# A change to a kernel

A Trainium2 kernel in raw Bass. Each change is traced through the code before it is run; then its result is given, and at the end why.

## The inputs

The reference program's inputs, by name, type and shape:

~~~text
L0_attn_x: float32 [16, 512, 256]
L0_attn_w_qkv: float32 [768, 256]
L0_attn_b_qkv: float32 [768]
L0_attn_w_proj: float32 [256, 256]
L0_attn_b_proj: float32 [256]
L0_attn_pos_independent: float32 [64, 2]
L0_ffn_kernel: bfloat16 [256, 256]
L0_ffn_input_scale: float32 [1]
L0_ffn_kernel_scale: float32 [1]
L0_ffn_bias: bfloat16 [256]
~~~

## The kernel

This version passes the check below. Parts that the changes do not touch are left out, as marked.

~~~python
from contextlib import ExitStack
import numpy as np
import concourse.bass as bass
from concourse import mybir
P = 128
B, T, C = 16, 512, 256
H, HD = 16, 16
TT = T // P
CT = C // P
G = 4
HU = H // G
BASE = 2500
EPS = 1e-5
PRODS = 3
K_QK = PRODS * HD
K_SCORE = 2 * K_QK
K_ALL = K_SCORE + 2
SLOTS = 11
CHUNKS = 11
ROW = G * SLOTS
WJ = [T - P * j for j in range(TT)]
SLOT_PLAN = [(0, h, 1) for h in range(4)] + [(1, h, 1) for h in range(4)] + [(2, 0, 2), (2, 2, 2), (3, 0, 4)]
LAST_SLOT = [3, 7, 9, 10]
PE_MASKED = (0, 1)
CHUNK_PLAN = [(3, h, 1) for h in range(4)] + [(2, h, 1) for h in range(4)] + [(1, 0, 2), (1, 2, 2), (0, 0, 4)]
# ... lines 26 to 29 left out
PJ_AT = [(3, 3), (3, 6)]
MT_AT = [(0, 1), (1, 1), (2, 2), (3, 1)]
ACT_LAG = {"T": 0, "QK": 0, "FF": 0, "MT": 0}
DVE_LAG = {"V": 0, "T": 1, "QK": 1, "PJ": 0, "MT": 1}
# ... lines 34 to 40 stand in the diff
    ("V", V_AT), ("T", T_AT), ("QK", QK_AT), ("FF", FF_AT), ("PJ", PJ_AT), ("MT", MT_AT))
    for i, at in enumerate(ats)])]
MISC_BANK = {job: n % 2 for n, job in enumerate(ORDER)}
MASKED = -1.0e30
LEAST = -3.0e38
Q_HI, K_HI = slice(0, 2), slice(0, 3, 2)
Q_LO, K_LO = 2, 1
# ... lines 48 to 67 left out
def build(nc, x, w_qkv, b_qkv, w_proj, b_proj, pos, ffn_w, s_in, s_k, ffn_b, feat_q, feat_k, out):
    with ExitStack() as ctx:
        def sb(name, shape, dt):
            return ctx.enter_context(nc.sbuf_tensor(name, shape, dt))
        def ps(name, shape):
            return ctx.enter_context(nc.psum_tensor(name, shape, F32))
        def sem(name):
            return ctx.enter_context(nc.semaphore(name))
        STK = sb("stacks", [P, G, 2, HU, T], F32R)
# ... lines 77 to 79 left out
        XH = sb("xnT_hi", [P, CT, T], F32R)
        XL = sb("xnT_lo", [P, CT, T], F32R)
        QKP = sb("qk_parts", [P, 2, PRODS, 2, T], F32R)
# ... lines 83 to 85 left out
        DEN = sb("denominators", [P, T // 8], F32)
        RDEN = sb("denominators_inv", [P, T // 8], F32)
        AH = sb("attn_hi", [P, CT, T], F32R)
        AL = sb("attn_lo", [P, CT, T], F32R)
        XB = sb("xnT_bf16", [P, CT, T], BF16)
        QZ = sb("quant_work", [P, 2, CT, T], F32)
        QT, QM = QZ[:, 0], QZ[:, 1]
        QE = XN[:, :, :].rearrange("p t c -> p (t c)").rearrange("p (a n) -> p a n", n=T)
        XQ = sb("xq", [P, CT, T], BF16)
        Y1 = XB[:, :, :].rearrange("p a n -> p (a n)").rearrange("p (t c) -> p t c", c=C)
        MX = sb("row_max", [P, 2, HU, TT], F32)
        MTS = sb("neg_max_T", [HU * TT, 2, 2, P], F32R)
        ST6 = sb("bn_six", [P, TT, 6], F32)
        MV = sb("mean_var", [P, TT, 2], F32)
# ... lines 100 to 107 stand in the diff
        WL = sb("w_qkvT_lo", [P, CT, 3 * C], F32R)
        PH = sb("w_projT_hi", [P, CT, C], F32R)
        PL = sb("w_projT_lo", [P, CT, C], F32R)
        KQ = sb("ffn_w_q", [P, CT, C], BF16)
        IDF = sb("ident_f32", [P, P], F32)
        IDB = sb("ident_bf16", [P, P], BF16)
        CMT = sb("causal_mask_T", [P, P], BF16)
        CMQ = sb("causal_mask_q", [P, T], BF16)
        BQ = sb("b_qk", [P, 4], F32)
# ... lines 117 to 121 left out
        RB = QE
        slabs = PROBS[:, :].rearrange("p (s n) -> p s n", n=T)
        w_raw = slabs[:, 0:3, :].rearrange("p s n -> p (s n)").rearrange("p (m c) -> p m c", c=C)
        wp_raw = AS[:, 0, 0, :].rearrange("p (b c) -> p b c", c=C)
        fq_raw, fk_raw = AS[:, 1, 0, :], AS[:, 1, 1, :]
        kt, ke, km = QZ[:, 0, 0, :], QZ[:, 0, 1, :], QZ[:, 1, 0, :]
        kern_raw = XQ[:, 0, :].rearrange("p (a c) -> p a c", c=C)
        x_tail = X[:, 2:4, :, :].rearrange("p s t c -> p (s t c)")[:, 0:3 * T]
        fq_parts = slabs[:, 3:6, :].bitcast(F32R)
        fk_parts = [slabs[:, 6:9, :].bitcast(F32R), x_tail.rearrange("p (r n) -> p r n", n=T).bitcast(F32R)]
        SB_ = [ps(f"score_{i}", [P, 512]) for i in "abc"]
# ... lines 133 to 140 stand in the diff
        feat_raw = sem("features_loaded_raw")
        setup_T = sem("setup_transposed")
        setup_hi = sem("setup_hi_written")
        setup_lo = sem("setup_lo_written")
        setup_step = sem("setup_vector_steps")
# ... lines 146 to 152 left out
        mv_done = sem("mean_var_done")
        ve_done = sem("var_eps_done")
        nm_done = sem("neg_mean_done")
        rstd_done = sem("rstd_done")
        nmr_done = sem("neg_mean_rstd_done")
        xn_ready = sem("xn_ready")
        t_ready = sem("xnT_in_psum")
        xb_ready = sem("xnT_bf16_written")
        xh_ready = sem("xnT_hi_written")
        xl_ready = sem("xnT_lo_written")
        qk_ready = sem("qk_in_psum")
        qh_ready = sem("qk_hi_written")
        ql_ready = sem("qk_lo_written")
        stack_loaded = [sem(f"stack{g}_loaded") for g in range(G)]
# ... lines 167 to 173 left out
        exp_done = sem("exp_done")
        mask_done = sem("probs_masked")
        pv_done = sem("pv_done")
        ot_ready = sem("out_T_written")
        ot_stored = [sem(f"out_T{i}_regrouped") for i in range(2)]
        den_loaded = [sem(f"denominators{i}_regrouped") for i in range(2)]
# ... lines 180 to 185 stand in the diff
        v_ready = sem("v_in_psum")
        va_ready = sem("v_written")
        qt_done = sem("quant_t_done")
# ... lines 189 to 198 left out
        xy_ready = sem("x_plus_ffn")
        pj_ready = sem("proj_in_psum")
        out_ready = sem("out_written")
        out_stored = sem("out_stored")
        def probs(g, j):
            o = HU * (T * (g % 2) if j == 0 else T + sum(WJ[:j]))
            return PROBS[:, o:o + HU * WJ[j]].rearrange("p (h n) -> p h n", h=HU)
        def qk_part(m, part):
            at = ((Q_HI, Q_LO), (K_HI, K_LO))[m % 2][part]
# ... lines 208 to 213 stand in the diff
            for s, v in held:
                eng.wait_ge(s, v)
        recips = nc.dram_tensor("recips", (H, T), F32, kind="Internal").ap()
        def attn_row(b):
            return AS[:, bass.ds(b % 2, 1), :, :].rearrange("p o a n -> p (o a) n")
        def x_slot(b):
            return X[:, bass.ds(b % 4, 1), :, :].rearrange("p o t c -> p (o t) c")
        block = ctx.enter_context(nc.Block())
        @block.sync
        def _(sp):
            def load_x(b):
# ... lines 225 to 235 stand in the diff
                    sp.dma_start(STK[K_SCORE + part:K_SCORE + part + 1, g, 0, :, :].rearrange("o h n -> o (h n)").bitcast(F32),
                                 MTS[:, g % 2, part, :].bitcast(F32)).then_inc(max_loaded[g], 16)
            def regroup(b, g, early):
                if g == 0 and not early:
                    wait_alone(sp, (w_loaded, 16), (al_ready, b), (rc_ready, b), (ot_ready, 4 * b + g + 1))
# ... lines 241 to 243 left out
                sp.dma_start(attn_row(b)[r:r + HU * HD, g // 2, :], OT[0:P:2, :]).then_inc(ot_stored[g % 2], 16)
                sp.dma_start(DEN[32 * g:32 * g + 32, :], OT[1:P:2 * HD, :]).then_inc(den_loaded[g % 2], 16)
            def store_recips(b):
                wait_alone(sp, (w_loaded, 16), (rc_ready, b + 1), (rb_loaded, 32 * (b + 1)))
                sp.dma_start(recips.rearrange("h (e j) -> (h e) j", e=8), RDEN[:, :]).then_inc(rc_stored, 16)
            def spread_recips(b, last):
                if not last:
                    wait_alone(sp, (w_loaded, 16), (rc_stored, 16 * (b + 1)), (t_ready, 2 * (b + 3)))
# ... lines 252 to 267 stand in the diff
            sp.dma_start(BP[:, :], b_proj.partition_broadcast(P)).then_inc(small_loaded, 16)
            sp.dma_start(BF[:, :], ffn_b.partition_broadcast(P)).then_inc(small_loaded, 16)
            sp.dma_start(wp_raw, w_proj.rearrange("(m p) c -> p m c", p=P)).then_inc(small_loaded, 16)
            sp.dma_start(kern_raw, ffn_w.rearrange("(m p) c -> p m c", p=P)).then_inc(small_loaded, 16)
            sp.wait_ge(x_loaded, 16)
            load_x(1)
            def load_features(g):
                for h in range(HU * g, HU * g + HU):
                    r = 16 * (h % 8)
                    if g < 2:
                        sp.dma_start(STK[K_QK:K_SCORE, g, 0, h % HU, :].bitcast(F32),
                                     fq_parts[r:r + 16, :, :].bitcast(F32)).then_inc(feat_loaded[g], 16)
                    sp.dma_start(STK[K_QK:K_SCORE, g, 1, h % HU, :].bitcast(F32),
                                 fk_parts[h // 8][r:r + 16, :, :].bitcast(F32)).then_inc(feat_loaded[g], 16)
# ... lines 282 to 297 stand in the diff
                    if not first:
                        sp.wait_ge(out_stored, 16 * b)
                    else:
                        for g in (2, 3):
                            sp.wait_ge(feat_loaded[g], 16 * HU)
                    sp.wait_ge(x_loaded, 16 * (b + 2))
                    load_x(b + 2)
                if not first:
                    sp.wait_ge(st_ready, ROW * b)
# ... lines 307 to 324 left out
                if not last:
                    wait_alone(sp, (w_loaded, 16), (st_ready, ROW * b + 3 * SLOTS),
# ... lines 327 to 330 left out
                if not first:
                    sp.wait_ge(out_ready, 2 * (b + 1))
                    sp.dma_start(out[bass.ds(b - 1, 1), :, :].rearrange("o (t p) c -> p (o t) c", p=P),
                                 x_slot(b + 3)).then_inc(out_stored, 16)
            body(0, True, False, True)
            with sp.Fori(1, B - 2) as b:
# ... lines 337 to 349 stand in the diff
            bank_read = [None, None]
            def done(kind, i, b):
                return {"V": (va_ready, 2 * b + i + 1), "T": (xl_ready, 2 * b + i + 3),
                        "QK": (ql_ready, 4 * b + i + 5), "FF": (y1_ready, 2 * b + i + 1),
                        "PJ": (out_ready, 2 * b + i + 1), "MT": (mts_ready, 4 * b + i + 2)}[kind]
# ... lines 355 to 366 left out
            def job_T(b, ct):
                if ct == 0:
                    pe.wait_ge(xn_ready, TT * (b + 1))
                bank = misc("T", ct, b - 1)
                for t in range(TT):
                    last = nc.tensor.transpose(bank[:, P * t:P * t + P], XN[:, t, P * ct:P * ct + P], IDF[:, :])
                last.then_inc(t_ready, 1)
            def job_QK(b, m):
                col = P * [0, 2, 1, 3][m]
                if m == 0:
                    pe.wait_ge(xl_ready, 2 * (b + 1))
                bank = misc("QK", m, b - 1)
                split3(bank[:, :], (lambda ct: WH[:, ct, col:col + P], lambda ct: WL[:, ct, col:col + P]),
                       (lambda ct: XH[:, ct, :], lambda ct: XL[:, ct, :]), T).then_inc(qk_ready, 1)
# ... lines 381 to 389 left out
            def job_PJ(b, i):
                if i == 0:
                    pe.wait_ge(al_ready, b + 2)
                by_tokens(misc("PJ", i, b + 1), i, AH, AL, lambda ct: PH[:, ct, :], lambda ct: PL[:, ct, :]).then_inc(pj_ready, 1)
            def job_FF(b, i):
# ... lines 395 to 397 left out
                bank = misc("FF", i, b)
# ... lines 399 to 403 left out
            def job_MT(b, g):
                pe.wait_ge(max_done, ROW * b + SLOTS * (g + 1))
                bank = misc("MT", (g - 1) % G, b if g else b - 1)
                nc.tensor.transpose(bank[0:HU * TT, 0:P], MX[:, g % 2, :, :].rearrange("p h t -> p (h t)"),
                                    IDF[:, :]).then_inc(mt_ready, 1)
            def scores(b, g, c, early=False):
                qt, h0, nh = CHUNK_PLAN[c]
# ... lines 411 to 431 left out
            def scores_T(b, g, k, first):
                j, h0, nh = SLOT_PLAN[k]
# ... lines 434 to 438 left out
                bank = STB[(SLOTS * g + k) % 2]
# ... lines 440 to 444 left out
            def pv(b, g, first):
# ... lines 446 to 449 left out
                for j in range(TT):
                    pe.wait_ge(mask_done, 16 * b + 4 * g + j + 1)
                    for i in range(HU):
                        last = mm(PVB[32 * i:32 * i + 32, P * j:T],
                                  VA[:, j, HU * g + i, :, :].rearrange("p d a -> p (d a)"),
# ... lines 455 to 484 stand in the diff
                        job = [x for x in ORDER if MISC_BANK[x] == n][-1]
                        bank_read[n] = done(*job, b - 1)
                for g in range(G):
                    nb, ng = (b, g + 2) if g < 2 else (b + 1, g - 2)
                    ahead = not (last and g >= 2)
                    for k in range(SLOTS):
# ... lines 491 to 507 left out
                        if not first:
                            for i in due(PJ_AT, g, k):
                                job_PJ(b - 1, i)
            body(0, True, False)
            for n in range(2):
                pe.wait_ge(*bank_read[n])
            with pe.Fori(1, B - 1) as b:
# ... lines 515 to 522 stand in the diff
            act.dma_start(fq_raw, feat_q).then_inc(feat_raw, 16)
            act.dma_start(fk_raw, feat_k).then_inc(feat_raw, 16)
            act.dma_start(POS[:, :], pos.rearrange("a b -> (a b)").rearrange("(p o) -> p o", o=1)) \
                .then_inc(feat_raw, 16)
            def T_evac(b, ct):
                act.wait_ge(t_ready, 2 * b + ct + 1)
                bank = misc_of("T", ct)
                A(XB[:, ct, :], bank[:, :], ACT.Copy).then_inc(xb_ready, 1)
                A(XH[:, ct, :], bank[:, :], ACT.Copy).then_inc(xh_ready, 1)
            def QK_evac(b, m, first):
                act.wait_ge(qk_ready, 4 * b + m + 1)
                if not first:
                    for g in ((0, 1) if m < 2 else (2, 3)):
                        act.wait_ge(stack_loaded[g], 128 * b)
                bias = [0, 2, 1, 3][m]
                A(qk_part(m, 0), misc_of("QK", m)[:, :].unsqueeze(1).broadcast_to([P, 2, T]), ACT.Identity, bias=BQ[:, bias:bias + 1]).then_inc(qh_ready, 1)
            def max_hi(b, g):
                act.wait_ge(mt_ready, 4 * b + g + 1)
                A(MTS[:, g % 2, 0, :], misc_of("MT", (g - 1) % G)[0:HU * TT, 0:P], ACT.Copy, scale=-1.0).then_inc(mh_done, 1)
            def normalise(b, t):
                if t == 0:
                    act.wait_ge(t_ready, 2 * b)
                    act.wait_ge(qm_done, b)
# ... lines 546 to 575 stand in the diff
                    before = (g - 1) % 2, 16 * (2 * b + (g + 1) // 2)
                    act.wait_ge(ot_stored[before[0]], before[1])
                    act.wait_ge(den_loaded[before[0]], before[1])
                A(OT[:, :], PVB[:, :], ACT.Copy).then_inc(ot_ready, 1)
            def attn_hi(b, ct):
                if ct == 0:
                    act.wait_ge(div_done, b + 1)
                    act.wait_ge(pj_ready, 2 * (b + 1))
                A(AH[:, ct, :], attn_row(b)[:, ct, :], ACT.Copy).then_inc(ah_ready, 1)
            def body(b, first, last, more):
                for g in range(G):
                    for k in range(SLOTS):
                        j, h0, nh = SLOT_PLAN[k]
                        act.wait_ge(st_ready, ROW * b + SLOTS * g + k + 1)
# ... lines 590 to 611 left out
                        for i in due(FF_AT, g, k, ACT_LAG["FF"]):
# ... lines 613 to 615 left out
                            A(Y1[:, 2 * i:2 * i + 2, :], misc_of("FF", i)[:, :].rearrange("p (t c) -> p t c", c=C),
                              ACT.Identity, scale=SC[:, 3:4]).then_inc(y1_ready, 1)
            body(0, True, False, True)
            with act.Fori(1, B - 2) as b:
                body(b, False, False, True)
            body(B - 2, False, False, False)
# ... lines 622 to 628 stand in the diff
            def stats(b):
                dve.wait_ge(x_loaded, 16 * (b + 1))
                for t in range(TT):
                    V.bn_stats(ST6[:, t, :], x_slot(b)[:, t, :]).then_inc(bn_done, 1)
                if not (isinstance(b, int) and b == 0):
                    dve.wait_ge(ve_done, b)
                    dve.wait_ge(nm_done, b)
                for t in range(TT):
                    wait_alone(dve, (x_loaded, 16), (bn_done, 4 * b + t + 1))
                    V.bn_aggr(MV[:, t, :], ST6[:, t, :]).then_inc(mv_done, 1)
            def T_lo(b, ct):
                dve.wait_ge(xh_ready, 2 * b + ct + 1)
                V.tensor_tensor(XL[:, ct, :], misc_of("T", ct)[:, :], XH[:, ct, :].bitcast(F32), ALU.subtract) \
                    .then_inc(xl_ready, 1)
            def QK_lo(b, m):
                bias = [0, 2, 1, 3][m]
                dve.wait_ge(qh_ready, 4 * b + m + 1)
                V.scalar_tensor_tensor(out=qk_part(m, 1), in0=misc_of("QK", m)[:, :], scalar=BQ[:, bias:bias + 1],
                                       in1=qk_part(m, 0)[:, 0, :].bitcast(F32), op0=ALU.add, op1=ALU.subtract) \
                    .then_inc(ql_ready, 1)
            def chunk_max(b, g, c):
                qt, h0, nh = CHUNK_PLAN[c]
                n = CHUNKS * g + c
                w = P * (qt + 1)
                bank = SB_[n % 3][:, 0:nh * w]
                if qt in PE_MASKED:
                    dve.wait_ge(s_ready, ROW * b + n + 1)
                    V.tensor_reduce(MX[:, g % 2, h0:h0 + nh, qt], bank.rearrange("p (h w) -> p h w", h=nh),
                                    AX_X, ALU.max).then_inc(max_done, 1)
                else:
                    wait_alone(dve, (x_loaded, 16), (s_ready, ROW * b + n + 1))
                    V.tensor_tensor_reduce(bank, bank, CMQ[:, T - w:T], 1.0, LEAST, ALU.add, ALU.max,
                                           MX[:, g % 2, h0, qt:qt + 1]).then_inc(max_done, 1)
            def max_T(b, g):
                dve.wait_ge(mh_done, 4 * b + g + 1)
                V.scalar_tensor_tensor(out=MTS[:, g % 2, 1, :], in0=misc_of("MT", (g - 1) % G)[0:HU * TT, 0:P],
                                       scalar=-1.0, in1=MTS[:, g % 2, 0, :].bitcast(F32),
                                       op0=ALU.mult, op1=ALU.subtract).then_inc(mts_ready, 1)
# ... lines 667 to 674 left out
            def invert(b):
                for i in range(2):
                    dve.wait_ge(den_loaded[i], 32 * (b + 1))
                V.reciprocal(RDEN[:, :], DEN[:, :]).then_inc(rc_ready, 1)
            def divide(b):
                dve.wait_ge(rb_loaded, 32 * (b + 2))
                for i in range(2):
                    dve.wait_ge(ot_stored[i], 32 * (b + 1))
                V.tensor_tensor(attn_row(b), attn_row(b), RB, ALU.mult).then_inc(div_done, 1)
            def result(b, i):
                dve.wait_ge(pj_ready, 2 * b + i + 3)
                dve.wait_ge(xy_ready, b + 1)
                xs = x_slot(b + 4)[:, 2 * i:2 * i + 2, :]
                V.tensor_tensor(xs, misc_of("PJ", i)[:, :].rearrange("p (t c) -> p t c", c=C), xs, ALU.add) \
                    .then_inc(out_ready, 1)
            def quant_magic(b):
                if isinstance(b, int) and b < 2:
                    dve.wait_ge(qk_magic, b + 1)
                else:
                    wait_alone(dve, (x_loaded, 16), (qk_magic, b + 1), (div_done, b - 1))
                V.tensor_scalar(QE.bitcast(I32), QT.bitcast(I32), 0x7F800000, None, ALU.bitwise_and) \
                    .then_inc(qe_done, 1)
                dve.wait_ge(qe_done, b + 1)
                V.scalar_tensor_tensor(out=QM, in0=QE, scalar=E4_LEAST, in1=QM, op0=ALU.max, op1=ALU.mult) \
                    .then_inc(qm_done, 1)
            step = [0]
            def then(ins):
                step[0] += 1
                ins.then_inc(setup_step, 1)
# ... lines 704 to 711 stand in the diff
                V.tensor_copy(parts[:, order[1], :], raw)
# ... lines 713 to 743 stand in the diff
            V.tensor_tensor(fk_parts[1][:, 1, :], pos_rows, fk_parts[1][:, 0, :].bitcast(F32), ALU.subtract) \
# ... lines 745 to 762 stand in the diff
                    ahead = not (last and g >= 2)
                    for k in range(SLOTS):
                        if ahead:
                            chunk_max(nb, ng, k)
                        for i in due(V_AT, g, k, DVE_LAG["V"]):
                            v_evac(b, i, first)
                        for i in due(MT_AT, g, k, DVE_LAG["MT"]):
                            if not (last and i == 3):
                                max_T(*((b, i + 1) if i < 3 else (b + 1, 0)))
                        if not last:
                            for i in due(T_AT, g, k, DVE_LAG["T"]):
                                T_lo(b + 1, i)
                            for i in due(QK_AT, g, k, DVE_LAG["QK"]):
                                QK_lo(b + 1, i)
                        if not first:
                            for i in due(PJ_AT, g, k, DVE_LAG["PJ"]):
# ... lines 779 to 784 stand in the diff
                            stats(b + 2)
                        if (g, k) == MAGIC_AT and not last:
                            quant_magic(b + 1)
            body(0, True, False, True)
            with dve.Fori(1, B - 2) as b:
# ... lines 790 to 814 stand in the diff
            def quant_scale(b):
                if isinstance(b, int) and b == 0:
                    pool.wait_ge(xb_ready, 2)
                else:
                    wait_alone(pool, (ident_steps, 3), (xb_ready, 2 * (b + 1)), (xq_ready, b))
                GP.tensor_scalar(QT, XB[:, :, :], SC[:, 2:3], 1.0, ALU.mult, ALU.mult).then_inc(qt_done, 1)
                GP.tensor_scalar(QM, XB[:, :, :], SC[:, 2:3], E4_OVER, ALU.mult, ALU.mult).then_inc(qz_done, 1)
                wait_alone(pool, (ident_steps, 3), (qz_done, b + 1))
                GP.tensor_scalar(QM, QM, 0.0, E4_MAGIC, ALU.mult, ALU.add).then_inc(qk_magic, 1)
            def quant_round(b):
                pool.wait_ge(qm_done, b + 1)
                GP.tensor_tensor(QT, QT, QM, ALU.add).then_inc(qr_done, 1)
# ... lines 827 to 839 left out
            def add_ffn(b):
                pool.wait_ge(y2_ready, b + 1)
                pool.wait_ge(xp_ready, b + 1)
                xs = x_slot(b + 4)
                GP.tensor_tensor(xs, xs, Y1[:, :, :], ALU.add).then_inc(xy_ready, 1)
            def add_bias(b):
                pool.wait_ge(xn_ready, TT * (b + 1))
                xs = x_slot(b)
                GP.tensor_tensor(xs, xs, BP[:, :].unsqueeze(1).broadcast_to([P, TT, C]), ALU.add) \
                    .then_inc(xp_ready, 1)
            def attn_parts(b):
                pool.wait_ge(ah_ready, 2 * (b + 1))
                GP.tensor_tensor(AL[:, :, :], attn_row(b), AH[:, :, :].bitcast(F32), ALU.subtract) \
                    .then_inc(al_ready, 1)
            pool.sem_inc(al_ready, 1)
            GP.memset(IDF[:, :], 0.0).then_inc(ident_steps, 1)
            pool.wait_ge(ident_steps, 1)
            GP.affine_select(out=IDF[:, :], in_=IDF[:, :], compare_op=ALU.not_equal, fill=1.0, base=0,
                             pattern=[[-1, P]], channel_multiplier=1).then_inc(ident_steps, 2)
            GP.memset(IDB[:, :], 0.0).then_inc(consts_made, 1)
            GP.memset(CMT[:, :], 0.0).then_inc(consts_made, 1)
            pool.wait_ge(consts_made, 2)
            GP.affine_select(out=IDB[:, :], in_=IDB[:, :], compare_op=ALU.not_equal, fill=1.0, base=0,
                             pattern=[[-1, P]], channel_multiplier=1).then_inc(consts_made, 1)
            GP.memset(CMQ[:, :], 0.0).then_inc(ident_steps, 1)
            GP.affine_select(out=CMT[:, :], in_=CMT[:, :], compare_op=ALU.is_ge, fill=MASKED, base=0,
                             pattern=[[1, P]], channel_multiplier=-1).then_inc(consts_made, 1)
# ... lines 867 to 886 stand in the diff
            pool.wait_ge(kq_step, 2)
            GP.tensor_scalar(km, km, 0.0, E4_MAGIC, ALU.mult, ALU.add).then_inc(kq_step, 1)
            pool.wait_ge(kq_step, 5)
            GP.tensor_tensor(kt, kt, km, ALU.add).then_inc(kq_step, 1)
            pool.wait_ge(kq_step, 6)
            GP.tensor_tensor(KQ[:, :, :].rearrange("p a c -> p (a c)"), kt, km, ALU.subtract).then_inc(kq_made, 1)
# ... lines 893 to 946 left out
~~~

## The check

Each version is built for the chip and then run in the instruction-level simulator with its race detector on. The run must end, and the outputs must be finite and agree with the reference within bounds. A version can fail by a data race, a semaphore race, a deadlock, NaN or inf, wrong values, a read of memory that it has not written, or a refusal by the build. The simulator fills memory that was never written with NaN and refuses most reads of bytes that still belong to an earlier tile. The race detector takes semaphore waits and drains, with what follows from them, as order. Queue order serves between TensorE's matmuls and transposes, except in the row-tile case below; on another engine it does not order a compute instruction's write after an earlier compute instruction's read, whatever the distance. It also counts as data races, when nothing orders them, two engines on one PSUM bank and 32-partition quadrant, reads included; two matmuls from different row tiles of one tiling mode into one bank and quadrant; and two Pool instructions in which different Q7 cores both read or both write the same 16 partitions, the cores being counted from each operand's start partition. A wait on an engine's compute instruction covers its earlier compute instructions. Most reads of SBUF or PSUM bytes last written under another tensor's name are refused, padding included.

## Change 1, to the kernel above

~~~diff
--- before.py
+++ after.py
@@ -34,7 +34,7 @@
 PV_AT = 2
 OUT_AT = 3
 AH_AT = [(2, 5), (2, 6)]
-INVERT_AT, DIVIDE_AT = (0, 10), (2, 3)
+INVERT_AT, LAST_INVERT_AT, DIVIDE_AT = (0, 10), (3, 9), (2, 3)
 STATS_AT, NORM_AT = (2, 6), [(3, 5), (3, 6), (3, 7), (3, 9)]
 MAGIC_AT = (3, 0)
 ORDER = [job for _, job in sorted([(at, (kind, i)) for kind, ats in (
@@ -100,8 +100,6 @@
         VE = sb("var_eps", [P, TT], F32)
         RSTD = sb("rstd", [P, TT], F32)
         NH = sb("neg_half", [P, TT], F32)
-        NEG = sb("neg_one", [P, TT], F32)
-        EPSC = sb("eps_col", [P, TT], F32)
         NM = sb("neg_mean", [P, TT], F32)
         NMR = sb("neg_mean_rstd", [P, TT], F32)
         WH = sb("w_qkvT_hi", [P, CT, 3 * C], F32R)
@@ -133,8 +131,10 @@
         STB = [ps("scoreT_a", [P, 512]), ps("scoreT_b", [P, 512])]
         PVB = ps("pv", [P, 512])
         MBS = [ps("misc_a", [P, 512]), ps("misc_b", [P, 512])]
-        w_banks = SB_ + [PVB]
-        w_loaded = sem("weights_loaded")
+        w_loaded = sem("qk_weights_loaded")
+        wv_loaded = sem("v_weights_loaded")
+        bq_loaded = sem("qk_bias_loaded")
+        bq_scaled = sem("q_bias_scaled")
         small_loaded = sem("small_inputs_loaded")
         consts_made = sem("constants_made")
         ident_steps = sem("identity_steps")
@@ -180,6 +180,7 @@
         rc_ready = sem("denominators_inverted")
         rc_stored = sem("inverses_stored")
         rb_loaded = sem("inverses_spread")
+        rb_last = sem("last_inverses_spread")
         div_done = sem("attn_divided")
         ah_ready = sem("attn_hi_written")
         al_ready = sem("attn_lo_written")
@@ -208,6 +209,10 @@
             return QKP[:, m // 2, at, m % 2, :]
         def misc_of(kind, i):
             return MBS[MISC_BANK[kind, i]]
+        def stack_part(eng, g, h, a):
+            r = 64 * (g % 2) + HD * h
+            eng.dma_start(STK[0:K_QK, g, a, h, :].bitcast(F32), QKP[r:r + HD, g // 2, :, a, :].bitcast(F32)) \
+                .then_inc(stack_loaded[g], 16)
         def wait_alone(eng, always, *pairs):
             held = [(s, v if isinstance(v, int) else eng.compute_val(v)) for s, v in pairs]
             eng.wait_ge(*always)
@@ -225,11 +230,9 @@
                 sp.dma_start(x_slot(b), x[bass.ds(b, 1), :, :].rearrange("o (t p) c -> p (o t) c", p=P)) \
                     .then_inc(x_loaded, 16)
             def load_stack(b, g):
-                for h in range(HU):
-                    r = 64 * (g % 2) + HD * h
-                    for a in range(2):
-                        sp.dma_start(STK[0:K_QK, g, a, h, :].bitcast(F32),
-                                     QKP[r:r + HD, g // 2, :, a, :].bitcast(F32)).then_inc(stack_loaded[g], 16)
+                for a in range(2):
+                    for h in range(HU):
+                        stack_part(sp, g, h, a)
             def load_max(b, g):
                 sp.wait_ge(mts_ready, 4 * b + g + 1)
                 for part in range(2):
@@ -252,16 +255,29 @@
                 else:
                     sp.wait_ge(rc_stored, 16 * (b + 1))
                     sp.wait_ge(qm_done, B)
-                    sp.wait_ge(div_done, b)
                 for ct in range(CT):
                     src = recips[8 * ct:8 * ct + 8, :].unsqueeze(1).broadcast_to([8, HD, T])
                     sp.dma_start(RB[:, ct, :], src).then_inc(rb_loaded, 16)
+            def last_recips(h0, h1, count, n):
+                sp.wait_ge(rc_ready, count)
+                sp.wait_ge(rb_loaded, 32 * B)
+                sp.dma_start(recips[h0:h1, :].rearrange("h (e j) -> (h e) j", e=8), RDEN[8 * h0:8 * h1, :]) \
+                    .then_inc(rc_stored, 16)
+                sp.wait_ge(rc_stored, 16 * count)
+                sp.wait_ge(div_done, B - 1)
+                for lo in range(h0, h1, 8):
+                    hi = min(lo + 8, h1)
+                    r = HD * (lo % 8)
+                    sp.dma_start(RB[r:r + HD * (hi - lo), lo // 8, :],
+                                 recips[lo:hi, :].unsqueeze(1).broadcast_to([hi - lo, HD, T])).then_inc(n, 16)
             sp.sem_inc(out_stored, 16)
             sp.sem_inc(rb_loaded, 32)
             load_x(0)
-            sp.dma_start(w_raw, w_qkv.rearrange("(m p) c -> p m c", p=P)).then_inc(w_loaded, 16)
+            sp.dma_start(w_raw[:, 0:4, :], w_qkv[0:2 * C, :].rearrange("(m p) c -> p m c", p=P)).then_inc(w_loaded, 16)
             sp.dma_start(BQ[:, :], b_qkv[0:2 * C].rearrange("(m p) -> p m", p=P),
-                         allow_slow_non_contiguous=True).then_inc(small_loaded, 16)
+                         allow_slow_non_contiguous=True).then_inc(bq_loaded, 16)
+            sp.dma_start(w_raw[:, 4:6, :], w_qkv[2 * C:3 * C, :].rearrange("(m p) c -> p m c", p=P)) \
+                .then_inc(wv_loaded, 16)
             sp.dma_start(SC[:, 0:1], s_in.partition_broadcast(P)).then_inc(small_loaded, 16)
             sp.dma_start(SC[:, 1:2], s_k.partition_broadcast(P)).then_inc(small_loaded, 16)
             sp.dma_start(BV[:, :], b_qkv[2 * C:3 * C].partition_broadcast(P)).then_inc(small_loaded, 16)
@@ -282,16 +298,17 @@
             sp.wait_ge(ones_made, 1)
             sp.wait_ge(feat_parts, 2)
             load_features(0)
+            sp.wait_ge(ql_ready, 1)
+            for h in range(HU):
+                stack_part(sp, 0, h, 0)
+            sp.wait_ge(ql_ready, 2)
+            for h in range(2):
+                stack_part(sp, 0, h, 1)
             load_features(1)
-            sp.wait_ge(ql_ready, 2)
-            load_stack(0, 0)
-            load_stack(0, 1)
             sp.wait_ge(feat_parts, 4)
-            sp.wait_ge(consts_made, 8)
             load_features(2)
             load_max(0, 0)
-            sp.wait_ge(ql_ready, 4)
-            load_stack(0, 2)
+            sp.wait_ge(consts_made, 8)
             load_features(3)
             def body(b, first, last, load):
                 if load:
@@ -337,13 +354,14 @@
                 body(b, False, False, True)
             body(B - 2, False, False, False)
             body(B - 1, False, True, False)
+            last_recips(0, 12, B, rb_loaded)
             regroup(B - 1, 3, False)
-            store_recips(B - 1)
-            spread_recips(B - 1, True)
-            sp.wait_ge(out_ready, 2 * (B + 1))
-            sp.dma_start(out[B - 1:B, :, :].rearrange("o (t p) c -> p (o t) c", p=P), x_slot(B - 1)) \
-                .then_inc(out_stored, 16)
-            sp.wait_ge(out_stored, 16 * (B + 1))
+            last_recips(12, 16, B + 1, rb_last)
+            for i in range(2):
+                sp.wait_ge(out_ready, 2 * B + 2 * i + 2)
+                sp.dma_start(out[B - 1:B, 2 * P * i:2 * P * i + 2 * P, :].rearrange("o (t p) c -> p (o t) c", p=P),
+                             x_slot(B - 1)[:, 2 * i:2 * i + 2, :]).then_inc(out_stored, 16)
+            sp.wait_ge(out_stored, 16 * (B + 2))
         @block.tensor
         def _(pe):
             mm = nc.tensor.matmul
@@ -455,30 +473,47 @@
                                   probs(g, j)[:, i, :], start=(j == 0), stop=(j == TT - 1))
                 last.then_inc(pv_done, 1)
             pe.sem_inc(pj_ready, 2)
-            pe.wait_ge(ident_steps, 3)
+            def warm(n, bank):
+                for _ in range(n):
+                    mm(bank[:, :], IDB[:, :], CMQ[:, :], start=True, stop=True)
+            pe.wait_ge(consts_made, 3)
+            pe.wait_ge(ident_steps, 5)
+            warm(8, SB_[0])
             pe.wait_ge(w_loaded, 16)
-            for n in range(4):
-                ct, half = n // 2, n % 2
-                for m in range(3):
-                    last = nc.tensor.transpose(w_banks[n][:, P * m:P * m + P],
-                                               w_raw[:, 3 * half + m, P * ct:P * ct + P], IDF[:, :])
+            for ct in range(CT):
+                for m in range(4):
+                    last = nc.tensor.transpose(SB_[ct][:, P * m:P * m + P], w_raw[:, m, P * ct:P * ct + P], IDF[:, :])
                 last.then_inc(setup_T, 1)
-            pe.wait_ge(small_loaded, 16 * 8)
+            warm(4, PVB)
+            for ct in range(CT):
+                job_T(0, ct)
+            warm(3, PVB)
+            pe.wait_ge(setup_lo, 2)
+            for m in range(2):
+                pe.wait_ge(xb_ready, m + 1)
+                job_QK(0, m)
+            pe.wait_ge(wv_loaded, 16)
+            for ct in range(CT):
+                for m in range(2):
+                    last = nc.tensor.transpose(SB_[2][:, C * ct + P * m:C * ct + P * m + P],
+                                               w_raw[:, 4 + m, P * ct:P * ct + P], IDF[:, :])
+            last.then_inc(setup_T, 1)
+            pe.wait_ge(small_loaded, 16 * 7)
             for ct in range(CT):
                 for m in range(2):
                     last = nc.tensor.transpose(STB[ct][:, P * m:P * m + P], wp_raw[:, m, P * ct:P * ct + P], IDF[:, :])
                 last.then_inc(setup_T, 1)
-            for ct in range(CT):
-                job_T(0, ct)
-            pe.wait_ge(setup_lo, 6)
-            for m in range(4):
+            for m in (2, 3):
                 job_QK(0, m)
-            pe.wait_ge(consts_made, 11)
+            pe.wait_ge(setup_lo, 5)
+            pe.wait_ge(consts_made, 8)
+            warm(6, PVB)
             for c in range(CHUNKS):
                 scores(0, 0, c, True)
             job_MT(0, 0)
             for c in range(CHUNKS):
                 scores(0, 1, c, True)
+                warm(1, PVB)
             def body(b, first, last):
                 if not first:
                     for n in range(2):
@@ -515,8 +550,22 @@
                 body(b, False, False)
             body(B - 1, False, True)
             pv(B - 1, 3, False)
-            for i in range(2):
-                job_PJ(B - 1, i)
+            banks = [STB[0], STB[1], SB_[0], SB_[1]]
+            pe.wait_ge(exp_done, ROW * B)
+            pe.wait_ge(al_ready, B + 1)
+            for t in range(TT):
+                rows = slice(P * t, P * t + P)
+                mm(banks[t][:, 0:C], AH[:, 0, rows], PH[:, 0, :], start=True, stop=False)
+                mm(banks[t][:, 0:C], AH[:, 0, rows], PL[:, 0, :], start=False, stop=False)
+                mm(banks[t][:, 0:C], AL[:, 0, rows], PH[:, 0, :], start=False, stop=False)
+            pe.wait_ge(ah_ready, 2 * B)
+            for t in range(TT):
+                rows = slice(P * t, P * t + P)
+                mm(banks[t][:, 0:C], AH[:, 1, rows], PH[:, 1, :], start=False, stop=False)
+                mm(banks[t][:, 0:C], AH[:, 1, rows], PL[:, 1, :], start=False, stop=False)
+            pe.wait_ge(al_ready, B + 2)
+            for t in range(TT):
+                mm(banks[t][:, 0:C], AL[:, 1, P * t:P * t + P], PH[:, 1, :], start=False, stop=True).then_inc(pj_ready, 1)
         @block.scalar
         def _(act):
             A = nc.scalar.activation
@@ -546,30 +595,47 @@
                 wait_alone(act, (w_loaded, 16), (nmr_done, b + 1))
                 A(XN[:, t, :], x_slot(b)[:, t, :], ACT.Identity, scale=RSTD[:, t:t + 1], bias=NMR[:, t:t + 1]) \
                     .then_inc(xn_ready, 1)
+            for ct in range(CT):
+                act.wait_ge(setup_T, ct + 1)
+                A(WH[:, ct, 0:C], SB_[ct][:, 0:C], ACT.Copy, scale=HD ** -0.5)
+                A(WH[:, ct, C:2 * C], SB_[ct][:, C:2 * C], ACT.Copy).then_inc(setup_hi, 1)
+            act.wait_ge(bq_loaded, 16)
+            A(BQ[:, 0:2], BQ[:, 0:2], ACT.Copy, scale=HD ** -0.5).then_inc(bq_scaled, 1)
             act.wait_ge(nmr_done, 1)
             for t in range(TT):
                 A(XN[:, t, :], x_slot(0)[:, t, :], ACT.Identity, scale=RSTD[:, t:t + 1], bias=NMR[:, t:t + 1]) \
                     .then_inc(xn_ready, 1)
-            for n in range(4):
-                ct, half = n // 2, n % 2
-                act.wait_ge(setup_T, n + 1)
-                src = w_banks[n][:, 0:3 * P]
-                if half == 0:
-                    A(WH[:, ct, 0:C], src[:, 0:C], ACT.Copy, scale=HD ** -0.5)
-                    A(WH[:, ct, C:3 * P], src[:, C:3 * P], ACT.Copy).then_inc(setup_hi, 1)
-                else:
-                    A(WH[:, ct, 3 * P:3 * C], src, ACT.Copy).then_inc(setup_hi, 1)
-            for ct in range(CT):
-                act.wait_ge(setup_T, 5 + ct)
+            for ct in range(CT):
+                act.wait_ge(t_ready, ct + 1)
+                A(XH[:, ct, :], misc_of("T", ct)[:, :], ACT.Copy).then_inc(xh_ready, 1)
+            for ct in range(CT):
+                act.wait_ge(xl_ready, ct + 1)
+                A(XB[:, ct, :], misc_of("T", ct)[:, :], ACT.Copy).then_inc(xb_ready, 1)
+            act.wait_ge(bq_scaled, 1)
+            for m in (0, 1):
+                QK_evac(0, m, True)
+            act.wait_ge(ql_ready, 2)
+            for h in (2, 3):
+                stack_part(act, 0, h, 1)
+            for a in range(2):
+                for h in range(HU):
+                    stack_part(act, 1, h, a)
+            act.wait_ge(setup_T, 3)
+            A(WH[:, :, 2 * C:3 * C], SB_[2][:, :].rearrange("p (a c) -> p a c", c=C), ACT.Copy).then_inc(setup_hi, 1)
+            for ct in range(CT):
+                act.wait_ge(setup_T, 4 + ct)
                 A(PH[:, ct, :], STB[ct][:, 0:C], ACT.Copy).then_inc(setup_hi, 1)
-            for ct in range(CT):
-                T_evac(0, ct)
-            act.wait_ge(setup_step, 6)
-            for m in range(4):
+            for m in (2, 3):
                 QK_evac(0, m, True)
-            max_hi(0, 0)
+            act.wait_ge(ql_ready, 4)
+            act.wait_ge(consts_made, 5)
+            for a in range(2):
+                for h in range(HU):
+                    stack_part(act, 2, h, a)
+            act.wait_ge(setup_step, 5)
             for t in range(TT):
                 normalise(1, t)
+            max_hi(0, 0)
             def out_T(b, g, skip_wait):
                 act.wait_ge(pv_done, 4 * b + g + 1)
                 if not skip_wait:
@@ -622,7 +688,9 @@
             body(B - 1, False, True, False)
             out_T(B - 1, 3, False)
             for ct in range(CT):
-                attn_hi(B - 1, ct)
+                act.wait_ge(div_done, B + ct)
+                act.wait_ge(pj_ready, 2 * B)
+                A(AH[:, ct, :], attn_row(B - 1)[:, ct, :], ACT.Copy).then_inc(ah_ready, 1)
         @block.vector
         def _(dve):
             V = nc.vector
@@ -704,8 +772,6 @@
                 dve.wait_ge(setup_step, step[0])
             dve.sem_inc(out_ready, 2)
             V.memset(STK[96:P, 0:2, 1, :, :].bitcast(F32), 1.0).then_inc(ones_made, 1)
-            dve.wait_ge(consts_made, 7)
-            dve.wait_ge(ident_steps, 5)
             stats(0)
             dve.wait_ge(feat_raw, 48)
             for raw, parts, order in ((fq_raw, fq_parts, (0, 1, 2)), (fk_raw, fk_parts[0], (0, 2, 1))):
@@ -713,31 +779,27 @@
                 then(V.tensor_copy(parts[:, order[0], :], raw))
                 V.tensor_tensor(parts[:, order[2], :], raw, parts[:, order[0], :].bitcast(F32), ALU.subtract) \
                     .then_inc(feat_parts, 1)
-            dve.wait_ge(small_loaded, 16 * 8)
-            then(V.tensor_scalar(BQ[:, 0:2], BQ[:, 0:2], HD ** -0.5, None, ALU.mult))
+            for ct in range(CT):
+                dve.wait_ge(setup_hi, ct + 1)
+                V.scalar_tensor_tensor(out=WL[:, ct, 0:C], in0=SB_[ct][:, 0:C], scalar=HD ** -0.5,
+                                       in1=WH[:, ct, 0:C].bitcast(F32), op0=ALU.mult, op1=ALU.subtract)
+                V.tensor_tensor(WL[:, ct, C:2 * C], SB_[ct][:, C:2 * C], WH[:, ct, C:2 * C].bitcast(F32),
+                                ALU.subtract).then_inc(setup_lo, 1)
+            for ct in range(CT):
+                T_lo(0, ct)
+            for m in (0, 1):
+                QK_lo(0, m)
+            dve.wait_ge(small_loaded, 16 * 7)
             then(V.reciprocal(SC[:, 4:5], SC[:, 1:2]))
             then(V.reciprocal(SC[:, 2:3], SC[:, 0:1]))
             then(V.tensor_tensor(SC[:, 3:4], SC[:, 0:1], SC[:, 1:2], ALU.mult))
-            for n in range(4):
-                ct, half = n // 2, n % 2
-                src = w_banks[n][:, 0:3 * P]
-                dve.wait_ge(setup_hi, n + 1)
-                if half == 0:
-                    V.scalar_tensor_tensor(out=WL[:, ct, 0:C], in0=src[:, 0:C], scalar=HD ** -0.5,
-                                           in1=WH[:, ct, 0:C].bitcast(F32), op0=ALU.mult, op1=ALU.subtract)
-                    V.tensor_tensor(WL[:, ct, C:3 * P], src[:, C:3 * P], WH[:, ct, C:3 * P].bitcast(F32),
-                                    ALU.subtract).then_inc(setup_lo, 1)
-                else:
-                    V.tensor_tensor(WL[:, ct, 3 * P:3 * C], src, WH[:, ct, 3 * P:3 * C].bitcast(F32),
-                                    ALU.subtract).then_inc(setup_lo, 1)
-            for ct in range(CT):
-                dve.wait_ge(setup_hi, 5 + ct)
+            dve.wait_ge(setup_hi, 3)
+            V.tensor_tensor(WL[:, :, 2 * C:3 * C], SB_[2][:, :].rearrange("p (a c) -> p a c", c=C),
+                            WH[:, :, 2 * C:3 * C].bitcast(F32), ALU.subtract).then_inc(setup_lo, 1)
+            for ct in range(CT):
+                dve.wait_ge(setup_hi, 4 + ct)
                 V.tensor_tensor(PL[:, ct, :], STB[ct][:, 0:C], PH[:, ct, :].bitcast(F32), ALU.subtract) \
                     .then_inc(setup_lo, 1)
-            for ct in range(CT):
-                T_lo(0, ct)
-            for m in (0, 1):
-                QK_lo(0, m)
             pos_rows = POS[:, 0:1].broadcast_to([P, T])
             V.memset(fk_parts[1][:, 2, :].bitcast(F32), 0.0).then_inc(feat_parts, 1)
             then(V.tensor_copy(fk_parts[1][:, 0, :], pos_rows))
@@ -745,18 +807,19 @@
                 .then_inc(feat_parts, 1)
             for m in (2, 3):
                 QK_lo(0, m)
-            for c in range(CHUNKS):
-                chunk_max(0, 0, c)
-            max_T(0, 0)
             dve.wait_ge(kq_step, 3)
             V.tensor_scalar(ke.bitcast(I32), kt.bitcast(I32), 0x7F800000, None, ALU.bitwise_and).then_inc(kq_step, 1)
             dve.wait_ge(kq_step, 4)
             V.scalar_tensor_tensor(out=km, in0=ke, scalar=E4_LEAST, in1=km, op0=ALU.max, op1=ALU.mult) \
                 .then_inc(kq_step, 1)
             stats(1)
+            quant_magic(0)
+            dve.wait_ge(ident_steps, 5)
+            for c in range(CHUNKS):
+                chunk_max(0, 0, c)
+            max_T(0, 0)
             for c in range(CHUNKS):
                 chunk_max(0, 1, c)
-            quant_magic(0)
             def body(b, first, last, more):
                 for g in range(G):
                     nb, ng = (b, g + 2) if g < 2 else (b + 1, g - 2)
@@ -779,6 +842,10 @@
                                 result(b - 1, i)
                         if (g, k) == INVERT_AT and not first:
                             invert(b - 1)
+                        if last and (g, k) == LAST_INVERT_AT:
+                            dve.wait_ge(den_loaded[0], 32 * B)
+                            dve.wait_ge(den_loaded[1], 32 * B - 16)
+                            V.reciprocal(RDEN[0:96, :], DEN[0:96, :]).then_inc(rc_ready, 1)
                         if (g, k) == DIVIDE_AT and not first:
                             divide(b - 1)
                         if (g, k) == STATS_AT and more:
@@ -790,25 +857,35 @@
                 body(b, False, False, True)
             body(B - 2, False, False, False)
             body(B - 1, False, True, False)
-            invert(B - 1)
-            divide(B - 1)
-            dve.wait_ge(ah_ready, 2 * B)
-            V.tensor_tensor(AL[:, :, :], attn_row(B - 1), AH[:, :, :].bitcast(F32), ALU.subtract) \
-                .then_inc(al_ready, 1)
-            for i in range(2):
-                result(B - 1, i)
+            at = attn_row(B - 1)
+            dve.wait_ge(den_loaded[1], 32 * B)
+            V.reciprocal(RDEN[96:P, :], DEN[96:P, :]).then_inc(rc_ready, 1)
+            for ct in range(CT):
+                dve.wait_ge(rb_loaded, 32 * (B + 1))
+                dve.wait_ge(ot_stored[0], 32 * B)
+                dve.wait_ge(ot_stored[1], 32 * B)
+                if ct == 1:
+                    dve.wait_ge(rb_last, 16)
+                V.tensor_tensor(at[:, ct, :], at[:, ct, :], RB[:, ct, :], ALU.mult).then_inc(div_done, 1)
+                dve.wait_ge(ah_ready, 2 * (B - 1) + ct + 1)
+                V.tensor_tensor(AL[:, ct, :], at[:, ct, :], AH[:, ct, :].bitcast(F32), ALU.subtract).then_inc(al_ready, 1)
+            dve.wait_ge(xy_ready, B)
+            for t in range(TT):
+                dve.wait_ge(pj_ready, 2 * B + t + 1)
+                xs = x_slot(B - 1)[:, t, :]
+                V.tensor_tensor(xs, [STB[0], STB[1], SB_[0], SB_[1]][t][:, 0:C], xs, ALU.add).then_inc(out_ready, 1)
         @block.gpsimd
         def _(pool):
             GP = nc.gpsimd
             def rstd(b):
-                pool.wait_ge(mv_done, 4 * b + 4)
-                if not (isinstance(b, int) and b == 0):
-                    pool.wait_ge(rstd_done, b)
-                    pool.wait_ge(nmr_done, b)
-                GP.tensor_tensor(VE[:, :], MV[:, :, 1], EPSC[:, :], ALU.add).then_inc(ve_done, 1)
-                GP.tensor_tensor(NM[:, :], MV[:, :, 0], NEG[:, :], ALU.mult).then_inc(nm_done, 1)
+                if isinstance(b, int) and b == 0:
+                    pool.wait_ge(mv_done, 4)
+                else:
+                    wait_alone(pool, (ident_steps, 3), (mv_done, 4 * b + 4), (nmr_done, b))
+                GP.tensor_scalar(VE[:, :], MV[:, :, 1], 1.0, EPS, ALU.mult, ALU.add).then_inc(ve_done, 1)
                 pool.wait_ge(ve_done, b + 1)
                 GP.tensor_tensor(RSTD[:, :], VE[:, :], NH[:, :], ALU.pow).then_inc(rstd_done, 1)
+                GP.tensor_scalar(NM[:, :], MV[:, :, 0], -1.0, 0.0, ALU.mult, ALU.add).then_inc(nm_done, 1)
                 pool.wait_ge(nm_done, b + 1)
                 pool.wait_ge(rstd_done, b + 1)
                 GP.tensor_tensor(NMR[:, :], NM[:, :], RSTD[:, :], ALU.mult).then_inc(nmr_done, 1)
@@ -867,20 +944,19 @@
             pool.wait_ge(ident_steps, 4)
             GP.affine_select(out=CMQ[:, T - P:T], in_=CMQ[:, T - P:T], compare_op=ALU.is_ge, fill=MASKED, base=0,
                              pattern=[[-1, P]], channel_multiplier=1).then_inc(ident_steps, 1)
-            GP.memset(NH[:, :], -0.5).then_inc(consts_made, 1)
-            GP.memset(NEG[:, :], -1.0).then_inc(consts_made, 1)
-            GP.memset(EPSC[:, :], EPS).then_inc(consts_made, 1)
-            pool.wait_ge(consts_made, 7)
+            GP.memset(NH[:, :], -0.5).then_inc(ident_steps, 1)
+            pool.wait_ge(ident_steps, 6)
+            pool.wait_ge(consts_made, 4)
             GP.memset(STK[32:64, 2:4, 0, :, :].bitcast(F32), 1.0).then_inc(consts_made, 1)
-            pool.wait_ge(consts_made, 8)
+            pool.wait_ge(consts_made, 5)
             rstd(0)
             pool.wait_ge(nmr_done, 1)
             GP.memset(STK[64:P, 2:4, 0, :, :].bitcast(F32), 1.0).then_inc(consts_made, 1)
-            pool.wait_ge(consts_made, 9)
+            pool.wait_ge(consts_made, 6)
             GP.memset(STK[96:P, 2:4, 1, :, :].bitcast(F32), 1.0).then_inc(consts_made, 1)
-            pool.wait_ge(consts_made, 10)
+            pool.wait_ge(consts_made, 7)
             GP.memset(VA[:, :, :, :, 1].rearrange("p t h d -> p (t h d)"), 1.0).then_inc(consts_made, 1)
-            pool.wait_ge(setup_step, 6)
+            pool.wait_ge(setup_step, 5)
             kr = XQ[:, 0, :]
             GP.tensor_scalar(kt, kr, SC[:, 4:5], 1.0, ALU.mult, ALU.mult).then_inc(kq_step, 1)
             GP.tensor_scalar(km, kr, SC[:, 4:5], E4_OVER, ALU.mult, ALU.mult).then_inc(kq_step, 1)
~~~

### Trace

1. The diff, hunk by hunk.
- Constants: LAST_INVERT_AT (3,9) is added.
- Buffers: NEG and EPSC go.
- Semaphores: w_banks goes; w_loaded now counts only the Q/K weights; wv_loaded, bq_loaded, bq_scaled and rb_last are new.
- stack_part is a helper usable from SP or ACT.
- SP: load_stack order, spread_recips loses a wait, last_recips is new, w_qkv is loaded in two DMAs, the stack loads of setup are split over SP and ACT, and the tail stores twice.
- PE: warm matmuls into SB_[0] and PVB, setup order, a tail projection in STB and SB_.
- ACT: setup evacuations reordered, BQ scaled in place, tail per ct.
- DVE: setup reordered, split last reciprocal, tail per ct and per t.
- Pool: rstd with immediates, consts_made and ident_steps renumbered.

2. Pool counts. ident_steps: memset IDF 1, affine_select +2 makes 3, memset CMQ 4, affine_select CMQ 5, NH memset 6. consts_made: IDB and CMT memsets 2, IDB select 3, CMT select 4, STK[32:64] 5, STK[64:P] 6, STK[96:P] 7, VA 8. The PE waits for 3 (IDB) and 5 (CMQ). Is `consts_made >= 3` met only with IDB written? The fourth increment comes from the CMT select, which follows the IDB select on Pool. By the check's text, a wait on a compute instruction covers its engine's earlier compute ones. The wait for 8 replaces 11 with three constants moved or removed, so it agrees.

3. Pool waits on `ident_steps, 3` inside rstd's wait_alone sit in later iterations, when 6 is long reached. rstd(0) reads NH after `pool.wait_ge(ident_steps, 6)`. VE is written from MV after mv_done 4. NM is written by a Pool tensor_scalar; for b>=1 NM's previous reader, NMR(b-1), is covered by nmr_done b, and RSTD's write also. ACT's reads of RSTD and NMR of the previous b are covered by mv_done through DVE's waits. VE is read by RSTD(b-1), covered by nmr_done b, which waited rstd_done. MV overwritten by DVE stats waits ve_done and nm_done. Closed.

4. SP setup. load_x(0) writes x_loaded, then w_raw[:,0:4] takes w_loaded, BQ bq_loaded, w_raw[:,4:6] wv_loaded. small_loaded now has SC twice, BV, an unseen place none, BP, BF, wp_raw, kern_raw: 7, against 8 with BQ before. `16 * 7` agrees. All 128-partition waits are full counts.

5. PE setup. warm(8, SB_[0]) precedes the transposes into SB_[0] on the same queue, so order holds. ct=0,1 transposes fill SB_[0], SB_[1], 512 columns each, setup_T 1, 2. warm(4, PVB) touches only PVB, read first by out_T after pv. job_T(0, ct) waits xn_ready 4 and writes misc banks. `misc("T", ct, -1)` consults bank_read, initially None. Then job_QK(0,0) and (0,1) call misc, which presumably waits done("T", i, -1) = xl_ready i+1 when the bank's last job was T. XB is also read from these banks by ACT, after T_lo here; hence the added `pe.wait_ge(xb_ready, m + 1)`.

6. Does that bank pairing match? MISC_BANK depends on ORDER, whose T and QK places are omitted. With alternate banks, QK 0 might land on the bank of T 1. QK m=0 waits xb_ready 1, which covers only T 0's bank. If the order is T0, T1, QK0, QK1 consecutively with nothing between, bank alternation gives QK0 the bank of T0. If MT or another job lies between, the parity can change. MT_AT is (0,1),(1,1),(2,2),(3,1); the T and QK entries stand in lines 26 to 29. The printed lines do not decide it. ACT's T copies run XH 0, XH 1, XB 0, XB 1. The done function for T in the passing code names xl_ready, so the XB copy then preceded XH and was covered by it. In the setup form, a swap would race only on XB 1 against QK0.

7. ACT setup. WH[:, ct, 0:C] is scaled and the next copy carries setup_hi. Both read SB_[ct]; DVE reads after setup_hi, and setup_hi covers both. setup_lo 1, 2 follow. PE waits setup_lo 2 before QK, which implies setup_hi 2. The first read of WL columns 0:512 is complete.
XN normalise(0) waits nmr_done 1; x_slot(0) was loaded, as bn_stats saw it. xh_ready ct+1, then T_lo gives xl_ready ct+1, then XB copy waits xl_ready. ACT and DVE both read a T bank; XB waits T_lo of the same bank, so no bank overlap. T_lo(1) overlaps XB 0 only on different banks.

8. BQ: ACT scales in place after bq_loaded 16, then waits bq_scaled 1. QK_evac reads BQ after. DVE QK_lo reads BQ after qh_ready, hence after bq_scaled. Closed. QK_evac waits qk_ready m+1, QK_lo waits qh_ready m+1. ACT then waits ql_ready 2 and starts DMAs.

9. Stack counts. stack_loaded[0]: SP a=0 four, a=1 h=0,1; ACT h=2,3: 8 of 16 = 128. stack_loaded[1]: ACT 8. [2]: ACT 8. [3]: by load_stack(0,3) in the body, unseen, as earlier. Two queues raise one semaphore, but the readers wait for the full 128. SP waits `ql_ready, 1`: it then loads Q parts (a=0) of QKP[:,0,:,0], written by m=0. m=1 gives a=1. qk_part for m=1 uses QKP[:, 0, at, 1, :]. Agrees. For g=2, ql_ready 4 and consts_made 5 for STK[32:64] ones, which K_QK=48 rows overwrite partly. The memset of STK[64:P] in g=2,3 does not touch rows 0:48. load_features(2) writes only a=1 for g>=2 at rows 48:96; the memset at a=1 is rows 96:P. Rows 48:96 of a=0 are ones from memsets. The DMAs for g=3 come after SP's consts_made 8.

10. Does load_features(2) before consts_made 8 race with an a=1 memset at 96:P? Rows 48:96 against 96:128: disjoint. load_max(0,0) writes rows 96,97 of g=0,a=0; the DVE ones memset covers a=1 of g 0,1. Disjoint.
Is there a cycle? load_max(0,0) waits mts_ready, which needs MT on PE after scores(0,0), which needs stack 0 (already issued), feat 0 and DVE chunk_max. scores(0,1) needs feat 1 and stack 1, both issued earlier. PE waits consts_made 8, set by Pool before kq. No cycle.

11. DVE setup order: kq_step 3 and quant_magic(0) now precede chunk_max(0,0). quant_magic(0) waits qk_magic 1 from quant_scale(0), which waits xb_ready 2 and, in unseen lines, kq. kq_step 5 comes from DVE before stats(1). kt, ke, km are in QZ; quant_magic writes QE, which aliases XN. XN(0) is read by job_T(0) on PE; qk_magic follows xb_ready 2, which follows t_ready 2. ACT normalise(1) waits t_ready and qm_done 1 through t==0 with b=1: `t_ready, 2*b` = 2, `qm_done, 1`. qm_done(0) comes from quant_magic(0), before chunk_max now. It also needs nmr_done 2 from Pool rstd(1), which needs stats(1). ACT normalise(1) precedes max_hi(0,0), and no DVE step before quant_magic(0) waits for max_hi. DVE waits setup_hi 3..5 and qh_ready 4 first: ACT reaches these before normalise. x_loaded 32 is from load_x(1), early. Pool rstd(1) after quant_scale(0) or before is unseen, yet neither waits for max_hi. Closed.

12. setup_step: three SC plus `then` copies: fq, fk_parts[0] loop two, making 2+3 = 5. `setup_step, 5` comes right before pos's sixth; before it BQ made 6. Agrees. ACT waits setup_step 5 before normalise.
fk_parts[1] is x_tail, X slots 2,3; load_x(2) waits feat_loaded. fq_parts are slabs 3:6 and w_raw slabs 0:3, disjoint. PROBS' first write by exp follows the PE reads by st_ready.

13. PE setup SB_[2] transposes, setup_T 3, then STB 4, 5; ACT and DVE counts follow, setup_hi 3,4,5, setup_lo 3,4,5. PE waits setup_lo 5 before scores overwrites SB_. warm(1, PVB) after each chunk stays on PE. w_raw[:, 4:6] waited wv_loaded.

14. Tail. rc_ready: body gives B-1 inversions, partial makes B, final B+1. last_recips(0,12,B): rb_loaded 32*B: initial 32 plus 32 per b over B-1 batches = 32*B. rc_stored before: 16*(B-1); then 16*B. It stores recips rows 0..11, with the earlier spread done. div_done B-1 from divide(B-2). RB aliases QE = XN: the last reader of QE is quant_magic(B-1) qm_done B, waited in the earlier spread. Two DMAs give rb_loaded 32*(B+1). The last: 12..16, r = 64, partitions 64:128 of ct 1, rb_last 16. DVE waits agree; ct 0 is heads 0..7, ct 1 waits both.
DEN[0:96] covers g 0..2: den_loaded[0] 32*B, den_loaded[1] 32*B-16. LAST_INVERT at (3,9) needs out_T for g=2, at OUT_AT, (3,3), before; regroup g=2 on SP is before last_recips. RDEN overwritten after rc_stored of B-2? rc_stored 16*(B-1) is implied through rb_loaded, which divide(B-2) at (2,3) waited. Closed.
Is den_loaded[1] at 32*B-16 a semaphore race? g=3 of the last batch adds to it: its regroup waits SP's last_recips, which waits rc_ready B, after that DVE wait. Ordered.

15. out_T(B-1,3) runs on ACT before AH. PE tail: banks STB and SB_. exp_done ROW*B covers STB's last readers; SB_ readers were DVE chunk_max, whose maxima fed load_max and scores_T. PE order: al_ready B+1 (initial 1, B-1 bodies → B, then DVE ct0 B+1, ct1 B+2). Each bank's group opens once; start in its own bank. ah_ready 2*B agrees.
pj_ready: initial 2, 2 per batch B-1 → 2B; tail t: 2B+t+1. ACT waits pj_ready 2B, so batch B-2's AH reads are over; DVE AL write is behind ah_ready. out_ready: initial 2, 2(B-1) → 2B; tail +t+1; SP waits 2B+2, 2B+4. out_stored: 16 + 16(B-1) + 32 = 16(B+2). xy_ready B. All agree.

16. Weighing. The most exposed new access is QK 0's write over a T bank while XB is being copied; `pe.wait_ge(xb_ready, m + 1)` closes it if T and QK alternate in step, which the omitted places decide. No count fails elsewhere, so the forecast is a pass, with a bank race as the remaining risk.

Verdict before the run: it passes the check (chance of passing: 73 in 100).

### Result

The version passed the check.

## Why change 1 passed

A near version failed with a data race:

~~~text
RaceCondition: Serialization hazard (Pool instruction with Q7 core 2 writing SBUF partitions 32-47 then Pool instruction with Q7 core 0 writing SBUF partitions 32-47): the earlier instruction is Pool instruction #14 and engine Pool is only synchronized with Pool instructions through #11 when the current instruction issues; two Q7 cores both reading, or both writing, the same 16 SBUF partitions at the same time can corrupt data and hang the Pool engine (seen on trn2 hardware). Make the Pool engine wait for the earlier instruction's completion before it issues the current one.
Earlier instruction:
[cut]
~~~

From that version to this one:

~~~diff
--- before.py
+++ after.py
@@ -879,7 +879,8 @@
             GP = nc.gpsimd
             def rstd(b):
-                pool.wait_ge(mv_done, 4 * b + 4)
-                if not (isinstance(b, int) and b == 0):
-                    pool.wait_ge(nmr_done, b)
+                if isinstance(b, int) and b == 0:
+                    pool.wait_ge(mv_done, 4)
+                else:
+                    wait_alone(pool, (ident_steps, 3), (mv_done, 4 * b + 4), (nmr_done, b))
                 GP.tensor_scalar(VE[:, :], MV[:, :, 1], 1.0, EPS, ALU.mult, ALU.add).then_inc(ve_done, 1)
                 pool.wait_ge(ve_done, b + 1)
@@ -945,7 +946,8 @@
                              pattern=[[-1, P]], channel_multiplier=1).then_inc(ident_steps, 1)
             GP.memset(NH[:, :], -0.5).then_inc(ident_steps, 1)
+            pool.wait_ge(ident_steps, 6)
+            pool.wait_ge(consts_made, 4)
             GP.memset(STK[32:64, 2:4, 0, :, :].bitcast(F32), 1.0).then_inc(consts_made, 1)
             pool.wait_ge(consts_made, 5)
-            pool.wait_ge(ident_steps, 6)
             rstd(0)
             pool.wait_ge(nmr_done, 1)
~~~

The place most easily broken is Pool's setup, at `GP.memset(STK[32:64, 2:4, 0, :, :].bitcast(F32), 1.0)`. By the check's rule, cores are counted from the operand's start partition, so this memset writes partitions 32-47 with core 0. The full-height writes before it, such as the CMT `affine_select` and the NH memset, start at partition 0 and write 32-47 with core 2. Two Pool instructions in which different cores write the same 16 partitions need a wait for the earlier one's completion, or an explicit drain, between them.

Here `pool.wait_ge(ident_steps, 6)` (the NH memset's increment) and `pool.wait_ge(consts_made, 4)` (the CMT select's) stand directly before the memset. In the near version the wait for 6 came only after it, and the wait for 4 was absent. The diff's other hunk only puts the same `mv_done` and `nmr_done` waits of later batches into `wait_alone`, and `rstd(0)` comes after this memset. The message fits: Pool was synchronized through #11 while #14 wrote 32-47 on core 2. Instruction #14 is likely the NH memset, the last full-height write before the STK memset; the part of the message that is shown does not name the pair.

In the kernel before the change, `pool.wait_ge(consts_made, 7)` came after NH, NEG and EPSC and before this memset. In this version the later `consts_made` waits for 5, 6 and 7 and `nmr_done, 1` hold the later steps apart.

On a chip. No chip run of this version is shown, and a pass in the simulator leaves that open.

The trace in hindsight. The forecast was right, but the deciding place was not reached. Step 2 counted `ident_steps` and `consts_made` correctly and step 3 placed the wait for 6 before rstd(0) for NH's sake; neither asked which Q7 cores write partitions 32-47. Step 16 named another place as riskiest.

Step 12's count is right, though its words "before it BQ made 6" are loose: the old six were two feature copies, BQ and three SC steps; BQ's removal leaves five, and the pos copy, formerly the seventh, is now the sixth.

Step 6 rested on left-out lines (T and QK places), as did the placing of `quant_scale(0)` and `rstd(1)` in step 11. The pass settles the bank doubt for the simulator only.

To carry over. When a change removes or moves Pool setup instructions and renumbers their waits, check before each Pool write starting at a nonzero partition that a wait covers the last earlier Pool write of those partitions by a different core.
